# Routed-expert page loop shortened to the usual page count, with the tail under a run-time condition and the surrounding schedule re-timed

A Trainium2 kernel in Tile, reviewed for correctness before it was run.

## The reference

~~~python
import numpy as np
import jax
import jax.numpy as jnp
def _softmax(x, axis=-1):
    return jax.nn.softmax(x, axis=axis)
def _gelu(x):
    return jax.nn.gelu(x, approximate=True)
def _silu(x):
    return jax.nn.silu(x)
def _sigmoid(x):
    return jax.nn.sigmoid(x)
def _layernorm(x, axis=-1, eps=1e-05):
    m = jnp.mean(x, axis=axis, keepdims=True)
    v = jnp.var(x, axis=axis, keepdims=True)
    return (x - m) / jnp.sqrt(v + eps)
def _scatter_add(tgt, idx, src, axis=0):
    return tgt.at[idx].add(src)
def _segment_sum(src, seg, n):
    return jax.ops.segment_sum(src, seg, n)
kernel_name = 'mk_hybrid_d1_jaxref_r8_6d8276'
def setup_inputs(seed: int=0):
    np.random.seed(seed)
    _w = jnp.asarray
    def _L0_attn_a_setup():
        import jax, jax.numpy as jnp
        import numpy as np
        B, T, C = (8, 128, 256)
        def wkv(time_decay, time_first, k, v):
            w = -jnp.exp(time_decay)
            u = time_first
            b, t, c = k.shape
            k_t = jnp.transpose(k, (1, 0, 2))
            v_t = jnp.transpose(v, (1, 0, 2))
            def step(carry, kv):
                p, q, o = carry
                kt, vt = kv
                no = jnp.maximum(o, u + kt)
                A = jnp.exp(o - no)
                Bc = jnp.exp(u + kt - no)
                y = (A * p + Bc * vt) / (A * q + Bc)
                no2 = jnp.maximum(w + o, kt)
                A2 = jnp.exp(w + o - no2)
                B2 = jnp.exp(kt - no2)
                return ((A2 * p + B2 * vt, A2 * q + B2, no2), y)
            init = (jnp.zeros((b, c), k.dtype), jnp.zeros((b, c), k.dtype), jnp.full((b, c), -1e+38, k.dtype))
            _, y = jax.lax.scan(step, init, (k_t, v_t))
            return jnp.transpose(y, (1, 0, 2))
        key = jax.random.key(seed)
        k1, k2, k3, k4, k5 = jax.random.split(key, 5)
        x = jax.random.normal(k1, (B, T, C), dtype=jnp.float32)
        W_rvk = jax.random.normal(k2, (3 * C, C), dtype=jnp.float32) / np.sqrt(C).astype(np.float32)
        W_out = jax.random.normal(k3, (C, C), dtype=jnp.float32) / np.sqrt(C).astype(np.float32)
        time_decay = jax.random.normal(k4, (C,), dtype=jnp.float32) * 0.1
        time_first = jax.random.normal(k5, (C,), dtype=jnp.float32) * 0.1
        return {'x': x, 'W_rvk': W_rvk, 'W_out': W_out, 'time_decay': time_decay, 'time_first': time_first}
    _L0_attn_a_in = _L0_attn_a_setup()
    def _L0_attn_b_setup():
        import jax, jax.numpy as jnp
        import numpy as np
        B, S, HID, QK, H = (2, 256, 256, 256, 16)
        DK, DV = (QK // H, HID // H)
        EPS = 1e-05
        key = jax.random.key(seed)
        ks = jax.random.split(key, 8)
        sd = 1.0 / np.sqrt(HID)
        inp = {'x': jax.random.normal(ks[0], (B, S, HID), jnp.float32), 'wq': jax.random.normal(ks[1], (HID, QK), jnp.float32) * sd, 'bq': jnp.zeros((QK,), jnp.float32), 'wk': jax.random.normal(ks[2], (HID, QK), jnp.float32) * sd, 'bk': jnp.zeros((QK,), jnp.float32), 'wv': jax.random.normal(ks[3], (HID, HID), jnp.float32) * sd, 'bv': jnp.zeros((HID,), jnp.float32), 'wg': jax.random.normal(ks[4], (HID, HID), jnp.float32) * sd, 'bg': jnp.zeros((HID,), jnp.float32), 'wo': jax.random.normal(ks[5], (HID, HID), jnp.float32) * sd, 'bo': jnp.zeros((HID,), jnp.float32), 'gn_w': jnp.ones((HID,), jnp.float32), 'gn_b': jnp.zeros((HID,), jnp.float32), 'gamma': 1.0 - jnp.exp(jnp.linspace(-np.log(32.0), -np.log(512.0), H)).astype(jnp.float32)}
        return inp
    _L0_attn_b_in = _L0_attn_b_setup()
    def _L0_ffn_setup():
        import jax, jax.numpy as jnp
        import numpy as np
        B, T, D = (2, 128, 256)
        E, F, K = (64, 64, 4)
        S, HS = (2, 64 * 4)
        key = jax.random.key(seed)
        ks = jax.random.split(key, 9)
        s = 0.02
        f32 = jnp.float32
        return {'x': jax.random.normal(ks[0], (B, T, D), f32), 'router_w': jax.random.normal(ks[1], (D, E), f32) * s, 'router_bias': jnp.zeros((E,), f32), 'wg': jax.random.normal(ks[2], (E, D, F), f32) * s, 'wu': jax.random.normal(ks[3], (E, D, F), f32) * s, 'wd': jax.random.normal(ks[4], (E, F, D), f32) * s, 'swg': jax.random.normal(ks[5], (S, D, HS), f32) * s, 'swu': jax.random.normal(ks[6], (S, D, HS), f32) * s, 'swd': jax.random.normal(ks[7], (S, HS, D), f32) * s}
    _L0_ffn_in = _L0_ffn_setup()
    _d = {'L0_attn_a_x': _L0_attn_a_in['x'], 'L0_attn_a_W_rvk': _L0_attn_a_in['W_rvk'], 'L0_attn_a_W_out': _L0_attn_a_in['W_out'], 'L0_attn_a_time_decay': _L0_attn_a_in['time_decay'], 'L0_attn_a_time_first': _L0_attn_a_in['time_first'], 'L0_attn_b_wq': _L0_attn_b_in['wq'], 'L0_attn_b_bq': _L0_attn_b_in['bq'], 'L0_attn_b_wk': _L0_attn_b_in['wk'], 'L0_attn_b_bk': _L0_attn_b_in['bk'], 'L0_attn_b_wv': _L0_attn_b_in['wv'], 'L0_attn_b_bv': _L0_attn_b_in['bv'], 'L0_attn_b_wg': _L0_attn_b_in['wg'], 'L0_attn_b_bg': _L0_attn_b_in['bg'], 'L0_attn_b_wo': _L0_attn_b_in['wo'], 'L0_attn_b_bo': _L0_attn_b_in['bo'], 'L0_attn_b_gn_w': _L0_attn_b_in['gn_w'], 'L0_attn_b_gn_b': _L0_attn_b_in['gn_b'], 'L0_attn_b_gamma': _L0_attn_b_in['gamma'], 'L0_ffn_router_w': _L0_ffn_in['router_w'], 'L0_ffn_router_bias': _L0_ffn_in['router_bias'], 'L0_ffn_wg': _L0_ffn_in['wg'], 'L0_ffn_wu': _L0_ffn_in['wu'], 'L0_ffn_wd': _L0_ffn_in['wd'], 'L0_ffn_swg': _L0_ffn_in['swg'], 'L0_ffn_swu': _L0_ffn_in['swu'], 'L0_ffn_swd': _L0_ffn_in['swd']}
    _x0 = _d['L0_attn_a_x']
    _d['L0_attn_a_x'] = jax.random.normal(jax.random.fold_in(jax.random.key(seed), 1), (4, 1024, 256), dtype=_x0.dtype)
    del _x0
    return _d
def reference(L0_attn_a_x, L0_attn_a_W_rvk, L0_attn_a_W_out, L0_attn_a_time_decay, L0_attn_a_time_first, L0_attn_b_wq, L0_attn_b_bq, L0_attn_b_wk, L0_attn_b_bk, L0_attn_b_wv, L0_attn_b_bv, L0_attn_b_wg, L0_attn_b_bg, L0_attn_b_wo, L0_attn_b_bo, L0_attn_b_gn_w, L0_attn_b_gn_b, L0_attn_b_gamma, L0_ffn_router_w, L0_ffn_router_bias, L0_ffn_wg, L0_ffn_wu, L0_ffn_wd, L0_ffn_swg, L0_ffn_swu, L0_ffn_swd):
    def _L0_attn_a_ref(x, W_rvk, W_out, time_decay, time_first):
        import jax, jax.numpy as jnp
        import numpy as np
        B, T, C = (8, 128, 256)
        def wkv(time_decay, time_first, k, v):
            w = -jnp.exp(time_decay)
            u = time_first
            b, t, c = k.shape
            k_t = jnp.transpose(k, (1, 0, 2))
            v_t = jnp.transpose(v, (1, 0, 2))
            def step(carry, kv):
                p, q, o = carry
                kt, vt = kv
                no = jnp.maximum(o, u + kt)
                A = jnp.exp(o - no)
                Bc = jnp.exp(u + kt - no)
                y = (A * p + Bc * vt) / (A * q + Bc)
                no2 = jnp.maximum(w + o, kt)
                A2 = jnp.exp(w + o - no2)
                B2 = jnp.exp(kt - no2)
                return ((A2 * p + B2 * vt, A2 * q + B2, no2), y)
            init = (jnp.zeros((b, c), k.dtype), jnp.zeros((b, c), k.dtype), jnp.full((b, c), -1e+38, k.dtype))
            _, y = jax.lax.scan(step, init, (k_t, v_t))
            return jnp.transpose(y, (1, 0, 2))
        rvk = jnp.einsum('btc,dc->btd', x, W_rvk)
        r, v, k = jnp.split(rvk, 3, axis=-1)
        y = jax.nn.sigmoid(r) * wkv(time_decay, time_first, k, v)
        return jnp.einsum('btc,dc->btd', y, W_out)
    def _L0_attn_b_ref(x, wq, bq, wk, bk, wv, bv, wg, bg, wo, bo, gn_w, gn_b, gamma):
        import jax, jax.numpy as jnp
        import numpy as np
        B, S, HID, QK, H = (2, 256, 256, 256, 16)
        DK, DV = (QK // H, HID // H)
        EPS = 1e-05
        b, s, hid = x.shape
        h = gamma.shape[0]
        dk = wq.shape[1] // h
        dv = hid // h
        q = (x @ wq + bq).reshape(b, s, h, dk).transpose(0, 2, 1, 3)
        k = (x @ wk + bk).reshape(b, s, h, dk).transpose(0, 2, 1, 3)
        v = (x @ wv + bv).reshape(b, s, h, dv).transpose(0, 2, 1, 3)
        idx = jnp.arange(s)
        diff = idx[:, None] - idx[None, :]
        expn = jnp.maximum(diff, 0).astype(x.dtype)
        dmask = jnp.where(diff >= 0, gamma[:, None, None] ** expn, 0.0)
        scores = jnp.einsum('bhnd,bhmd->bhnm', q, k) * dmask
        ret = jnp.einsum('bhnm,bhmv->bhnv', scores, v)
        mean = ret.mean(axis=(2, 3), keepdims=True)
        var = ((ret - mean) ** 2).mean(axis=(2, 3), keepdims=True)
        norm = (ret - mean) * jax.lax.rsqrt(var + EPS)
        norm = norm * gn_w.reshape(h, dv)[None, :, None, :] + gn_b.reshape(h, dv)[None, :, None, :]
        ro = norm.transpose(0, 2, 1, 3).reshape(b, s, hid)
        gate = jax.nn.silu(x @ wg + bg)
        out = gate * ro @ wo + bo
        return out
    def _L0_ffn_ref(x, router_w, router_bias, wg, wu, wd, swg, swu, swd):
        import jax, jax.numpy as jnp
        import numpy as np
        B, T, D = (2, 128, 256)
        E, F, K = (64, 64, 4)
        S, HS = (2, 64 * 4)
        b, t, d = x.shape
        flat = x.reshape(b * t, d)
        n = flat.shape[0]
        logits = flat @ router_w
        scores = jax.nn.softmax(logits, axis=-1)
        _, topk_idx = jax.lax.top_k(logits + router_bias, K)
        topk_scores = jnp.take_along_axis(scores, topk_idx, axis=-1)
        topk_scores = topk_scores / topk_scores.sum(axis=-1, keepdims=True)
        comb = jnp.zeros((n, E), dtype=flat.dtype).at[jnp.arange(n)[:, None], topk_idx].set(topk_scores)
        g = jax.nn.silu(jnp.einsum('nd,edf->nef', flat, wg))
        u = jnp.einsum('nd,edf->nef', flat, wu)
        routed = jnp.einsum('ne,nef,efd->nd', comb, g * u, wd)
        sg = jax.nn.silu(jnp.einsum('nd,sdh->nsh', flat, swg))
        su = jnp.einsum('nd,sdh->nsh', flat, swu)
        shared = jnp.einsum('nsh,shd->nd', sg * su, swd)
        return (routed + shared).reshape(b, t, d)
    x = L0_attn_a_x
    x = x + _L0_attn_a_ref(_layernorm(x, axis=-1), L0_attn_a_W_rvk, L0_attn_a_W_out, L0_attn_a_time_decay, L0_attn_a_time_first)
    x = x + _L0_ffn_ref(_layernorm(x, axis=-1), L0_ffn_router_w, L0_ffn_router_bias, L0_ffn_wg, L0_ffn_wu, L0_ffn_wd, L0_ffn_swg, L0_ffn_swu, L0_ffn_swd)
    x = x + _L0_attn_b_ref(_layernorm(x, axis=-1), L0_attn_b_wq, L0_attn_b_bq, L0_attn_b_wk, L0_attn_b_bk, L0_attn_b_wv, L0_attn_b_bv, L0_attn_b_wg, L0_attn_b_bg, L0_attn_b_wo, L0_attn_b_bo, L0_attn_b_gn_w, L0_attn_b_gn_b, L0_attn_b_gamma)
    x = x + _L0_ffn_ref(_layernorm(x, axis=-1), L0_ffn_router_w, L0_ffn_router_bias, L0_ffn_wg, L0_ffn_wu, L0_ffn_wd, L0_ffn_swg, L0_ffn_swu, L0_ffn_swd)
    return x
_drawn_inputs = setup_inputs
def setup_inputs(seed=0):
    import zlib
    import numpy as np
    out = dict(_drawn_inputs(seed))
    spreads = {'L0_attn_b_bq': (0.0, 0.1),
     'L0_attn_b_bk': (0.0, 0.1),
     'L0_attn_b_bv': (0.0, 0.1),
     'L0_attn_b_bg': (0.0, 0.1),
     'L0_attn_b_bo': (0.0, 0.1),
     'L0_attn_b_gn_w': (1.0, 0.2),
     'L0_attn_b_gn_b': (0.0, 0.1),
     'L0_ffn_router_bias': (0.0, 0.8)}
    factors = {'L0_attn_a_time_decay': 2.845,
     'L0_attn_a_time_first': 3.613,
     'L0_ffn_router_w': 8.0,
     'L0_ffn_wg': 8.0,
     'L0_ffn_wu': 8.0,
     'L0_ffn_wd': 8.0}
    for name, (base, spread) in spreads.items():
        noise = np.random.default_rng([zlib.crc32(name.encode()), seed]).standard_normal(out[name].shape)
        drawn = base * np.exp(spread * noise) if base else spread * noise
        out[name] = jnp.asarray(drawn.astype(out[name].dtype))
    for name, factor in factors.items():
        out[name] = (out[name] * factor).astype(out[name].dtype)
    return out
~~~

## The kernel before

This version passed the check below.

Parts that the change does not touch are left out, as marked.

~~~python
from contextlib import ExitStack
import numpy as np
import concourse.bass as bass
import concourse.tile as tile
from concourse import mybir
from concourse._compat import with_exitstack
from concourse.masks import make_identity
F32 = mybir.dt.float32
BF16 = mybir.dt.bfloat16
I32 = mybir.dt.int32
U32 = mybir.dt.uint32
AF = mybir.ActivationFunctionType
ALU = mybir.AluOpType
AX = mybir.AxisListType
PSUM = bass.MemoryType.PSUM
DRAM = bass.MemoryType.DRAM
SP = mybir.EngineType.SP
P = 128
D = 256
KC = D // P
SEG = 512
TT = SEG // P
E = 64
F = 64
TOPK = 4
EPS = 1e-5
H = 16
HD = D // H
HPB = P // HD
GR = 32
NG = P // GR
CH = 128
CAP = 60.0
QS = 256
def bc(ap, axis, n):
    a = ap.unsqueeze(axis)
    shape = list(a.shape)
    shape[axis] = n
    return a.to_broadcast(shape)
def track(steps, lo, hi):
    return [(lo + (hi - lo) * n / len(steps), step) for n, step in enumerate(steps)]
def merge(*tracks):
    for _, step in sorted((s for t in tracks for s in t), key=lambda s: s[0]):
        step()
@with_exitstack
def hybrid_kernel(ctx: ExitStack, tc: tile.TileContext, a: dict, out: bass.AP):
    nc = tc.nc
    B, T, _ = a["x"].shape
    N = B * T
    NSEG = N // SEG
    SPB = T // SEG
    NS = a["swd"].shape[0] // P
    NPAGE = (N * TOPK + E * (P - 1)) // P
    NPAIR = (NPAGE + 1) // 2
    def seg_dram(t, i):
        b, s = divmod(i, SPB)
        return t[b, s * SEG : (s + 1) * SEG, :].rearrange("(t p) d -> p t d", p=P)
    const = ctx.enter_context(tc.tile_pool(name="const", bufs=1))
    dram = ctx.enter_context(tc.tile_pool(name="dram", bufs=1, space=DRAM))
    psum = ctx.enter_context(tc.tile_pool(name="psum", bufs=3, space=PSUM))
    def bank(tag, name, shape=None):
        return psum.tile(shape or [P, SEG], F32, tag=tag, bufs=dict(A=4, B=3, C=1)[tag], name=name)
    ident = const.tile([P, P], F32, name="ident")
    make_identity(nc, ident)
    eps_t = const.tile([P, 1], F32, name="eps_t")
    nc.vector.memset(eps_t, EPS)
    xs = [const.tile([P, TT, D], F32, name=f"x{i}") for i in range(NSEG)]
    nc.sync.dma_start(out=xs[0], in_=seg_dram(a["x"], 0))
    ones = const.tile([P, P], BF16, name="ones")
    nc.vector.memset(ones, 1.0)
    upper = const.tile([P, P], BF16, name="upper")
    nc.gpsimd.affine_select(
        out=upper, in_=ones, compare_op=ALU.is_ge, fill=0.0, base=-1,
        pattern=[[1, P]], channel_multiplier=-1,
    )
    experts_i = const.tile([P, E], I32, name="experts_i")
    nc.gpsimd.iota(experts_i, pattern=[[1, E]], base=0, channel_multiplier=0)
    experts = const.tile([P, E], F32, name="experts")
    nc.vector.tensor_copy(out=experts, in_=experts_i)
    none = const.tile([P, E], F32, name="none")
    nc.vector.memset(none, 0.0)
    none_b = const.tile([P, E], BF16, name="none_b")
    nc.vector.memset(none_b, 0.0)
    first_row = const.tile([P, P], BF16, name="first_row")
    nc.gpsimd.memset(first_row, 0.0)
    nc.gpsimd.memset(first_row[0:1, :], 1.0)
    pages_i = const.tile([P, 2], I32, name="pages_i")
    nc.gpsimd.iota(pages_i, pattern=[[1, 2]], base=0, channel_multiplier=2)
    pages = const.tile([P, 2], F32, name="pages")
    nc.vector.tensor_copy(out=pages, in_=pages_i)
    wr_sb = const.tile([P, KC, E], F32, name="wr_sb")
    rbias = const.tile([P, E], F32, name="rbias")
    WD = KC * 2 * F
    wx = dram.tile([E, P, WD + P], F32, name="wx")
    sent = dram.tile([NPAIR * P, 2, D], F32, name="sent")
    made = dram.tile([NPAIR * P, 2, D], F32, name="made")
    rows_sent = sent.rearrange("r j d -> (r j) d")
    rows_made = made.rearrange("r j d -> (r j) d")
    def pairs_until(i):
        return min(NPAIR, (((i + 1) * SEG * TOPK + E * (P - 1)) // P + 1) // 2)
    PACE, LAG = 2, 7.0
    big = ctx.enter_context(tc.tile_pool(name="big", bufs=1))
    def wide(n, name):
        return big.tile([P, 4 * D], F32, tag=f"wide{n}", name=name)
    def load_router():
        nc.sync.dma_start(out=wr_sb, in_=a["router_w"].rearrange("(k p) f -> p k f", p=P))
        nc.sync.dma_start(out=rbias, in_=a["router_bias"].partition_broadcast(P))
    def load_shared(what, place=wide):
        got = []
        for n, w in enumerate(("swg", "swu", "swd")):
            t = place(n, f"{what}{w}").rearrange("p (k f) -> p k f", f=a[w].shape[1])
            nc.sync.dma_start(out=t, in_=a[w].rearrange("(k p) f -> p k f", p=P))
            got.append(t)
        return got
    def clear_pages(zeros, lo, hi):
        nc.sync.dma_start(
            out=sent[lo * P : hi * P].rearrange("(c p) j d -> p c (j d)", p=P),
            in_=bc(zeros, 1, hi - lo),
        )
    def lay_out_experts():
# ... lines 121 to 132 left out
    W, Z = 2 * CH, CH - 1
    tab = dram.tile([P, H, W], F32, name="tab")
    def layernorm(pool, tiles, i, rows=None):
        n = len(tiles)
        mv = pool.tile([P, n, 2], F32, tag="ln_mv", name=f"mv_{i}")
        for t, xt in enumerate(tiles):
            st = pool.tile([P, 6], F32, tag="ln_st", name=f"st_{i}_{t}")
            nc.vector.bn_stats(out=st, in_=xt)
            nc.vector.bn_aggr(out=mv[:, t, :], in_=st)
        rstd = pool.tile([P, n], F32, tag="ln_rstd", name=f"rstd_{i}")
        nc.scalar.activation(out=rstd, in_=mv[:, :, 1], func=AF.Sqrt, bias=eps_t)
        nc.vector.reciprocal(out=rstd, in_=rstd)
        off = pool.tile([P, n], F32, tag="ln_off", name=f"off_{i}")
# ... lines 146 to 149 left out
        xn = where.tile([P, n, D], F32, tag="ln_xn", bufs=bufs, name=f"xn_{i}")
        for t, xt in enumerate(tiles):
# ... lines 152 to 154 left out
            )
        return xn
    def transposed(xn, n, xnT, i):
        for k in range(KC):
# ... lines 159 to 164 left out
    class Ffn:
        def __init__(self, name, pool, keep, deep):
# ... lines 167 to 169 left out
            self.rows = (pool, 2)
            self.end, self.room = none, None
            self.upto = self.keep.tile([P, NSEG, E], F32, tag="upto", bufs=1, name=f"upto_{name}")
        def route(self, i):
# ... lines 174 to 179 left out
            def logits():
# ... lines 181 to 188 left out
                lg = pool.tile([P, TT, E], F32, tag="lg", name=f"lg_{nm}")
                nc.scalar.copy(out=lg, in_=lp)
                st["lg"] = lg
            def pick():
                lg = st["lg"]
                sel = pool.tile([P, TT, E], F32, tag="sel", bufs=1, name=f"sel_{nm}")
                nc.vector.tensor_add(out=sel, in0=lg, in1=bc(rbias, 1, TT))
                m8 = pool.tile([P, TT, 8], F32, tag="m8", name=f"m8_{nm}")
                ix = pool.tile([P, TT, 8], U32, tag="ix", name=f"ix_{nm}")
                for t in range(TT):
                    nc.vector.max(out=m8[:, t, :], in_=sel[:, t, :])
                    nc.vector.max_index(out=ix[:, t, :], in_max=m8[:, t, :], in_values=sel[:, t, :])
                ixf = pool.tile([P, TT, TOPK], F32, tag="ixf", name=f"ixf_{nm}")
                nc.vector.tensor_copy(out=ixf, in_=ix[:, :, :TOPK])
                oh = pool.tile([P, TT, TOPK, E], BF16, tag="oh", bufs=1, name=f"oh_{nm}")
                nc.vector.tensor_tensor(
                    out=oh.rearrange("p t k e -> p (t k) e"), in0=bc(experts, 1, TT * TOPK),
                    in1=bc(ixf.rearrange("p t k -> p (t k)"), 2, E), op=ALU.is_equal,
                )
                st["oh"] = oh
            def rank():
                oh = st["oh"]
                rk = bank("B", f"rk_{nm}", [P, TT + 1, E])
                terms = []
                for k in range(TOPK):
                    for t in range(TT):
                        terms.append((rk[:, t, :], upper, oh[:, t, k, :]))
                        n = TT - t
                        terms.append((rk[:, t + 1 :, :], ones, bc(oh[:, t, k, :], 1, n)))
                room = bc(self.room if i else none_b, 1, TT + 1)
                nc.tensor.matmul(rk, lhsT=first_row, rhs=room, start=True, stop=False)
                for n, (o, l, r) in enumerate(terms):
                    nc.tensor.matmul(o, lhsT=l, rhs=r, start=False, stop=n + 1 == len(terms))
                st["rk"] = rk
            def place():
                rk, end = st["rk"], self.end
                total = rk[:, TT, :]
                def small(n, dt=F32):
                    return pool.tile([P, E], dt, tag=f"bk_{n}", bufs=1, name=f"{n}_{nm}")
                count = small("count", I32)
                nc.vector.tensor_scalar_add(out=count, in0=total, scalar1=float(P - 1))
                nc.vector.tensor_scalar(
# ... lines 231 to 234 left out
                nc.vector.tensor_copy(out=new, in_=count)
                upto = self.upto[:, i, :]
                nc.vector.tensor_tensor_scan(
                    out=upto, data0=none, data1=new,
                    initial=self.upto[:, i - 1, E - 1 : E] if i else 0.0, op0=ALU.add, op1=ALU.add,
                )
                nc.vector.tensor_sub(out=jump, in0=upto, in1=new)
                nc.vector.scalar_tensor_tensor(
                    out=jump, in0=jump, scalar=float(P), in1=end, op0=ALU.mult, op1=ALU.subtract
                )
                pos, far = (
                    pool.tile([P, TT, E], F32, tag=n, bufs=b, name=f"{n}_{nm}")
# ... lines 247 to 251 left out
                )
                nc.vector.tensor_add(out=far, in0=far, in1=bc(end, 1, TT))
                nc.vector.tensor_add(out=pos, in0=rk[:, :TT, :], in1=far)
                if i + 1 < NSEG:
# ... lines 256 to 261 left out
                    self.end = pool.tile([P, E], F32, tag="bk_end", name=f"end_{nm}")
                    nc.vector.tensor_add(out=self.end, in0=end, in1=more)
                    self.room = pool.tile([P, E], BF16, tag="bk_room", name=f"room_{nm}")
                    with nc.allow_low_precision("whole numbers from -127 to 0"):
                        nc.vector.scalar_tensor_tensor(
                            out=self.room, in0=new, scalar=-float(P), in1=total,
# ... lines 268 to 270 left out
            def of_picked(oh, v, what):
                tmp = pool.tile([P, TT, TOPK, E], F32, tag="tmp", bufs=1, name=f"{what}t_{nm}")
                nc.vector.tensor_mul(out=tmp, in0=oh, in1=bc(v, 2, TOPK))
                got = self.keep.tile([P, TT * TOPK], F32, tag=what, name=f"{what}_{nm}")
                nc.vector.tensor_reduce(
                    out=got, in_=tmp.rearrange("p t k e -> p (t k) e"), axis=AX.X, op=ALU.add
                )
                return got
            def weigh():
                row = of_picked(st["oh"], st["pos"], "row")
                to, sl, pg = (
                    self.keep.tile([P, TT * TOPK], U32, tag=n, bufs=b, name=f"{n}_{nm}")
# ... lines 283 to 289 left out
                nc.vector.tensor_scalar(
                    out=pg, in0=to, scalar1=P.bit_length() - 1, scalar2=1,
                    op0=ALU.logical_shift_right, op1=ALU.bitwise_and,
                )
# ... lines 294 to 297 left out
                nc.vector.tensor_tensor(out=to, in0=to, in1=sl, op=ALU.bitwise_or)
                nc.vector.tensor_tensor(out=to, in0=to, in1=pg, op=ALU.bitwise_or)
                st["to"] = to
                w = of_picked(st["oh"], st["lg"], "w")
                wv = w.rearrange("p (t k) -> p t k", k=TOPK)
                mx = pool.tile([P, TT], F32, tag="mx", name=f"mx_{nm}")
                nc.vector.tensor_reduce(out=mx, in_=wv, axis=AX.X, op=ALU.max)
                nc.vector.tensor_sub(out=wv, in0=wv, in1=bc(mx, 2, TOPK))
                nc.scalar.activation(out=w, in_=w, func=AF.Exp)
                sm = pool.tile([P, TT], F32, tag="sm", name=f"sm_{nm}")
                nc.vector.tensor_reduce(out=sm, in_=wv, axis=AX.X, op=ALU.add)
                nc.vector.reciprocal(out=sm, in_=sm)
                nc.vector.tensor_mul(out=wv, in0=wv, in1=bc(sm, 2, TOPK))
                self.pick[i] = dict(to=to, w=w)
            def send(t):
                for k in range(TOPK):
                    c = t * TOPK + k
                    ins = nc.gpsimd.indirect_dma_start(
                        out=rows_sent[: pairs_until(i) * 2 * P, :],
                        out_offset=bass.IndirectOffsetOnAxis(ap=st["to"][:, c : c + 1], axis=0),
                        in_=st["xn"][:, t, :], in_offset=None,
# ... lines 319 to 323 left out
                    tc.add_to_no_dep_group(group, ins.ins)
            return [norm, logits, pick, rank, place, weigh], [lambda t=t: send(t) for t in range(TT)]
        def shared(self, i):
            nm = f"{self.name}{i}"
            st = {}
            def up(c):
                if c == 0:
                    st["h"] = self.pool.tile([P, NS, SEG], F32, tag="sh", bufs=1, name=f"sh_{nm}")
# ... lines 332 to 337 left out
                            start=(k == 0), stop=(k == KC - 1),
                        )
                h = st["h"][:, c, :]
                nc.scalar.activation(out=h, in_=g, func=AF.Silu)
                nc.vector.tensor_mul(out=h, in0=u, in1=h)
            def down(q):
                o = bank("C", f"o_{nm}_{q}", [P, 2, D])
                for t in range(2):
                    s = slice((2 * q + t) * P, (2 * q + t + 1) * P)
                    for c in range(NS):
                        nc.tensor.matmul(
                            o[:, t, :], lhsT=st["h"][:, c, s], rhs=self.weights[2][:, c, :],
                            start=(c == 0), stop=(c == NS - 1),
                        )
                xt = xs[i][:, 2 * q : 2 * q + 2, :]
                nc.vector.tensor_add(out=xt, in0=o, in1=xt)
            return [lambda c=c: up(c) for c in range(NS)] + [
                lambda q=q: down(q) for q in range(TT // 2)
            ]
        def plan(self):
            before = self.pool.tile([P, 2, NSEG * E], F32, tag="tmp", bufs=1, name=f"before_{self.name}")
            nc.vector.tensor_tensor(
                out=before, in0=bc(self.upto.rearrange("p s e -> p (s e)"), 1, 2),
                in1=bc(pages, 2, NSEG * E), op=ALU.is_le,
            )
            taking = self.pool.tile([P, 2], F32, tag="taking", bufs=1, name=f"taking_{self.name}")
            nc.vector.tensor_reduce(out=taking, in_=before, axis=AX.X, op=ALU.add)
            self.owner = self.pool.tile([P, 2], I32, tag="plan", bufs=1, name=f"owner_{self.name}")
            nc.vector.tensor_copy(out=self.owner, in_=taking)
            nc.vector.tensor_scalar(
                out=self.owner, in0=self.owner, scalar1=E - 1, scalar2=None, op0=ALU.bitwise_and
            )
        def routed(self, pool):
            st = {}
            def load(p):
                nm = f"{self.name}{p}"
                _, got = nc.values_load_multi_w_load_instructions(
                    self.owner[p : p + 1, :], engines=[SP], min_val=0, max_val=E - 1,
                    skip_runtime_bounds_check_because="place() counts at most E - 1 experts",
                )
                x = pool.tile([P, 2, D], F32, tag="rx", bufs=self.deep[0], name=f"rx_{nm}")
                w = pool.tile([P, 2, WD + P], F32, tag="rw", bufs=self.deep[0], name=f"rw_{nm}")
                nc.sync.dma_start(out=x, in_=sent[p * P : (p + 1) * P])
                for j, e in enumerate(got):
                    nc.sync.dma_start(
                        out=w[:, j], in_=wx[bass.ds(e, 1)].rearrange("e p c -> p (e c)")
                    )
                st[p] = dict(x=x, w=w)
            def up(p):
                nm, s = f"{self.name}{p}", st[p]
                tp = bank("B", f"rt_{nm}", [P, KC, 2, P])
                for j in range(2):
                    for k in range(KC):
                        nc.tensor.transpose(
                            tp[:, k, j, :], s["x"][:, j, k * P : (k + 1) * P], ident
                        )
                xT = pool.tile([P, KC, 2, P], F32, tag="rxT", bufs=2, name=f"rxT_{nm}")
                nc.vector.tensor_copy(out=xT, in_=tp)
                s["xT"] = xT
            def mid(p):
                nm, s = f"{self.name}{p}", st[p]
                gu = bank("A", f"rg_{nm}", [P, 2, P])
                for j in range(2):
                    for k in range(KC):
                        nc.tensor.matmul(
                            gu[:, j, :], lhsT=s["w"][:, j, k * 2 * F : (k + 1) * 2 * F],
                            rhs=s["xT"][:, k, j, :], start=(k == 0), stop=(k == KC - 1),
                        )
                act = pool.tile([P, 2, P], F32, tag="rs", bufs=2, name=f"rs_{nm}")
                nc.scalar.activation(out=act[F:], in_=gu[:F], func=AF.Silu)
                h = pool.tile([P, 2, P], F32, tag="rh", bufs=2, name=f"rh_{nm}")
                nc.vector.tensor_mul(out=h[:F], in0=gu[F:], in1=act[F:])
                nc.scalar.copy(out=h[F:], in_=h[:F])
                s["h"] = h
            def down(p):
                nm, s = f"{self.name}{p}", st.pop(p)
                y = pool.tile([P, 2, D], F32, tag="ry", bufs=self.deep[1], name=f"ry_{nm}")
                for c in range(2):
                    r = slice(c * F, (c + 1) * F)
                    yp = bank("B", f"rp_{nm}_{c}", [P, 2, P])
                    for j in range(2):
                        nc.tensor.matmul(
                            yp[:, j, :], lhsT=s["h"][r, j, :], rhs=s["w"][r, j, WD:],
                            start=True, stop=True,
                        )
                    copy = nc.vector.tensor_copy if c and p < pairs_until(0) else nc.scalar.copy
                    copy(out=y[:, :, c * P : (c + 1) * P], in_=yp)
                nc.scalar.dma_start(out=made[p * P : (p + 1) * P], in_=y)
            def step(p):
                if p < NPAIR:
                    load(p)
                for d, f in ((2, up), (3, mid), (4, down)):
                    if 0 <= p - d < NPAIR:
                        f(p - d)
            return [lambda p=p: step(p) for p in range(NPAIR + 4)]
        def gather(self, i, pool):
            nm, s = f"{self.name}{i}", self.pick[i]
            ready = [min(NPAIR, pairs_until(i) + PACE * t) for t in range(TT)]
            got = {}
            def fetch(t):
                y = pool.tile([P, TOPK, D], F32, tag="gy", bufs=self.deep[2], name=f"gy_{nm}_{t}")
                for k in range(TOPK):
                    c = t * TOPK + k
                    nc.gpsimd.indirect_dma_start(
                        out=y[:, k, :], out_offset=None,
                        in_=rows_made[: ready[t] * 2 * P, :],
                        in_offset=bass.IndirectOffsetOnAxis(ap=s["to"][:, c : c + 1], axis=0),
                    )
                got[t] = y
            def add(t):
                for k in range(TOPK):
                    c = t * TOPK + k
                    tc.keep_in_program_order(nc.vector.scalar_tensor_tensor(
                        out=xs[i][:, t, :], in0=got[t][:, k, :], scalar=s["w"][:, c : c + 1],
                        in1=xs[i][:, t, :], op0=ALU.mult, op1=ALU.add,
                    ))
            return [lambda t=t: fetch(t) for t in range(TT)], [lambda t=t: add(t) for t in range(TT)]
        def gathers(self, pool, last=NSEG):
            out = []
            for i in range(last):
                at = pairs_until(i) + 3.5
                fetch, add = self.gather(i, pool)
                out += [track(fetch, at, at + PACE * TT), track(add, at + LAG, at + LAG + PACE * TT)]
            return out
    def stage_1(ctx: ExitStack, ffn, pf):
        pa = ctx.enter_context(tc.tile_pool(name="pa", bufs=1))
        rvk = pa.tile([P, KC, 3 * D], F32, name="rvk")
        wout = pa.tile([P, KC, D], F32, name="wout")
        w_t = pa.tile([P, KC], F32, name="w_t")
        u_t = pa.tile([P, KC], F32, name="u_t")
        nc.sync.dma_start(out=rvk, in_=a["W_rvk"].rearrange("(k p) d -> p k d", p=P))
        nc.sync.dma_start(out=w_t, in_=a["time_decay"])
        nc.sync.dma_start(out=u_t, in_=a["time_first"])
        nc.sync.dma_start(out=wout, in_=a["W_out"].rearrange("(k p) d -> p k d", p=P))
        load_router()
        ffn.weights = load_shared("f1_")
        nc.sync.dma_start(out=xs[1], in_=seg_dram(a["x"], 1))
        zeros = pa.tile([P, 2 * D], F32, name="zeros")
        nc.vector.memset(zeros, 0.0)
        done = 0
        for i in range(NSEG):
            if i > 1:
                nc.sync.dma_start(out=xs[i], in_=seg_dram(a["x"], i))
            clear_pages(zeros, done, pairs_until(i))
            done = pairs_until(i)
        w_neg = pa.tile([P, KC], F32, name="w_neg")
        nc.scalar.activation(out=w_neg, in_=w_t, func=AF.Exp)
        nc.vector.tensor_scalar_mul(out=w_t, in0=w_neg, scalar1=-1.0)
        u_cap, cap = pa.tile([P, KC], F32, name="u_cap"), pa.tile([P, 1], F32, name="cap")
# ... lines 487 to 491 left out
        def wkv(i):
            st = {}
            def norm():
                xn = layernorm(pf, [xs[i][:, t, :] for t in range(TT)], f"a{i}")
                st["xnT"] = pa.tile([P, KC, SEG], F32, tag="xnTa", bufs=2, name=f"xnT_a{i}")
                transposed(xn, TT, st["xnT"], f"a{i}")
            def project(hf, what):
                ps = bank("A", f"rvk_{i}_{hf}_{what}")
                lo = what * D + hf * P
                for k in range(KC):
                    nc.tensor.matmul(
                        ps, lhsT=rvk[:, k, lo : lo + P], rhs=st["xnT"][:, k, :],
                        start=(k == 0), stop=(k == KC - 1),
                    )
                return ps
            def work(tag, hf, width=SEG, bufs=2):
                return pa.tile([P, width], F32, tag=tag, bufs=bufs, name=f"{tag}_{i}_{hf}")
# ... lines 509 to 514 left out
            def start(t, hf, n, first):
                if i % SPB == 0:
                    nc.vector.memset(t[:, 0:1], first)
                else:
                    nc.vector.tensor_copy(out=t[:, 0:1], in_=carry[hf][n][:, SEG:])
                carry.setdefault(hf, {})[n] = t
            def weights(hf):
# ... lines 522 to 525 left out
                nc.vector.tensor_tensor_scan(
                    out=o[:, 1:], data0=w_t[:, hf : hf + 1].to_broadcast([P, SEG]), data1=k,
                    initial=o[:, 0:1], op0=ALU.add, op1=ALU.max,
                )
                nc.vector.tensor_sub(out=k, in0=k, in1=o[:, :SEG])
# ... lines 531 to 542 left out
            def sums(hf):
# ... lines 544 to 555 left out
                y = pa.tile([P, SEG], F32, tag=f"y{hf}", bufs=2, name=f"y_{i}_{hf}")
# ... lines 557 to 564 left out
            def output(h):
# ... lines 566 to 574 left out
                nc.vector.tensor_add(out=xt, in0=op, in1=xt)
            return norm, inputs, weights, sums, output
        g16 = const.tile([H, 1], F32, name="g16")
        nc.sync.dma_start(out=g16, in_=a["gamma"])
        pw16 = pf.tile([H, W], F32, tag="lg", name="pw16")
# ... lines 580 to 591 left out
        tracks = []
        for i in range(NSEG):
            norm, inputs, weights, sums, output = wkv(i)
            at = 2 * i
            tracks.append([(at - 2.9, norm)])
            for hf in range(KC):
                tracks.append([
                    (at + hf - 2 + 0.1 * n, lambda f=f, hf=hf: f(hf))
                    for n, f in ((0, inputs), (10, weights), (20, sums))
                ])
            tracks.append(track([lambda f=output, h=h: f(h) for h in range(TT // 2)], at + 1.6, at + 1.7))
            choose, send = ffn.route(i)
            tracks.append(track(choose, at + 1.8, at + 3.3))
            tracks.append(track(send, at + 3.3, at + 3.4))
            if i + 1 < NSEG:
                behind = max(0, i - NSEG + 4)
                tracks.append(track(ffn.shared(i), at + 2.2 + 2 * behind, at + 4.2 + 2 * behind))
        merge(*tracks)
        ffn.plan()
    def stage_2(ctx: ExitStack):
        pb = ctx.enter_context(tc.tile_pool(name="pb", bufs=1))
        pw = ctx.enter_context(tc.tile_pool(name="pw", bufs=2))
        NQ = T // QS
        CPQ = QS // CH
# ... lines 616 to 619 left out
        cols = {n: pb.tile([P, KC], F32, name=f"b_{n}") for n in ("bq", "bk", "bg", "gn_w", "gn_b")}
        for n, t in cols.items():
            nc.sync.dma_start(out=t, in_=a[n])
        bv_bc = pb.tile([P, D], F32, name="bv_bc")
        bo_3 = pb.tile([3, D], F32, name="bo_3")
        nc.sync.dma_start(out=bv_bc, in_=a["bv"].partition_broadcast(P))
        nc.sync.dma_start(out=bo_3, in_=a["bo"].partition_broadcast(3))
        bo_rows = pb.tile([3, D], BF16, name="bo_rows")
        part = pw.tile([3, D], BF16, tag="bo_part", bufs=1, name="bo_part")
        sums = pw.tile([3, D], F32, tag="bo_sums", bufs=1, name="bo_sums")
        nc.vector.memset(sums, 0.0)
        for n in range(3):
            with nc.allow_low_precision("the rest is in the next row"):
                nc.vector.tensor_copy(out=part, in_=bo_3)
            nc.vector.tensor_sub(out=bo_3, in0=bo_3, in1=part)
            nc.vector.scalar_tensor_tensor(
                out=sums, in0=part, scalar=ident[:3, n : n + 1], in1=sums, op0=ALU.mult, op1=ALU.add
            )
        with nc.allow_low_precision("each row is BF16"):
            nc.vector.tensor_copy(out=bo_rows, in_=sums)
        decay = pb.tile([P, H, CH], F32, name="decay")
# ... lines 641 to 644 left out
        qdec = pb.tile([P, KC, CH], F32, name="qdec")
# ... lines 646 to 653 left out
        hmask = pb.tile([P, HPB], F32, name="hmask")
# ... lines 655 to 663 left out
        odd = pb.tile([P, 2], F32, name="odd")
# ... lines 665 to 667 left out
        bq2 = pb.tile([P, KC, 2], F32, name="bq2")
        nc.vector.tensor_mul(out=bq2, in0=bc(cols["bq"], 2, 2), in1=bc(odd, 1, KC))
        stay = pb.tile([P, KC, P], F32, name="stay")
# ... lines 671 to 674 left out
        v_wide = [pb.tile([P, H // 2, 2, GR], F32, name=f"v_wide{n}") for n in range(2)]
        for t in v_wide:
            nc.gpsimd.memset(t, 0.0)
        def v_of(t):
            return bass.AP(
                tensor=t.tensor, offset=t.offset,
                ap=[list(t.ap[0]), [2 * GR, H // 2], [GR + HD, 2], [1, HD]],
            )
        hmean = pb.tile([P, HPB, HD], F32, name="hmean")
        nc.vector.tensor_scalar_mul(out=hmean, in0=bc(hmask, 2, HD), scalar1=1.0 / HD)
        def xtile(b, t):
            i, t = divmod(b * (T // P) + t, TT)
            return xs[i][:, t, :]
        def normed(b, s, what):
            xnT = pw.tile([P, KC, QS], F32, tag="xnTb", bufs=1, name=f"xnT_{what}{b}_{s}")
            tiles = [xtile(b, s * CPQ + t) for t in range(CPQ)]
            xn = layernorm(pw, tiles, f"{what}{b}_{s}")
            transposed(xn, CPQ, xnT, f"{what}{b}_{s}")
            return xnT
        def into(dst, func, bias):
            def take(m, ps):
                nc.scalar.activation(out=dst[:, m, :], in_=ps, func=func, bias=bias[:, m : m + 1])
            return take
        def project_T(take, w, xnT, name):
            for m in range(KC):
# ... lines 700 to 706 left out
        def batch(b):
            retT = pb.tile([P, KC, T], F32, tag="retT", name=f"retT_{b}")
            gT = pb.tile([P, KC, T], F32, tag="gT", name=f"gT_{b}")
            seg, ch, S = {}, {}, {}
            def enter(j):
                s, jj = divmod(j, CPQ)
                nm = f"{b}_{j}"
                if jj == 0:
                    xnT = normed(b, s, "b")
                    kT = pw.tile([P, KC, QS], F32, tag="kT", bufs=1, name=f"kT_{nm}")
                    qx = pw.tile([P, KC, CPQ, 2, CH], F32, tag="qx", bufs=1, name=f"qx_{nm}")
                    qs = pw.tile([P, KC, CPQ, CH], F32, tag="qs", name=f"qs_{nm}")
# ... lines 719 to 748 left out
                if j + 1 == T // CH:
                    return
                kp = bank("B", f"kp_{nm}", [P, D])
                for k in range(KC):
                    nc.tensor.transpose(kp[:, k * P : (k + 1) * P], kT[:, k, :], ident)
                kd = pw.tile([P, H, HD], F32, tag="kd", name=f"kd_{nm}")
# ... lines 755 to 759 left out
                new = pw.tile([P, KC, P], F32, tag="S", name=f"S_{nm}")
# ... lines 761 to 787 left out
            def decayed(j, g):
                pm = pw.tile([P, KC, 2, CH], F32, tag="pm", bufs=5, name=f"pm_{b}_{j}_{g}")
# ... lines 790 to 820 left out
            def stats():
                FM = 512
                mv = pw.tile([P, KC, 2], F32, tag="gmv", name=f"gmv_{b}")
                for k in range(KC):
                    st = pw.tile([P, T // FM, 6], F32, tag="gst", name=f"gst_{b}_{k}")
# ... lines 826 to 829 left out
                mean = pw.tile([P, KC], F32, tag="gmean", name=f"gmean_{b}")
                dev = pw.tile([P, KC], F32, tag="gdev", name=f"gdev_{b}")
                scale = pw.tile([P, KC], F32, tag="gscale", name=f"gscale_{b}")
# ... lines 833 to 846 left out
            def output(s):
# ... lines 848 to 855 left out
                for t in range(s * CPQ, (s + 1) * CPQ):
# ... lines 857 to 864 left out
                    nc.vector.tensor_add(out=xt, in0=op, in1=xt)
            return (
                [lambda j=j, g=g: part(j, g) for j in range(T // CH + 1) for g in range(NG)]
                + [stats]
                + [lambda s=s: output(s) for s in range(NQ)]
            )
        return batch
    keep = ctx.enter_context(tc.tile_pool(name="keep", bufs=NSEG))
    pf = ctx.enter_context(tc.tile_pool(name="pf", bufs=2))
    f1 = Ffn("f1_", pf, keep, (4, 2, 4))
    f2 = Ffn("f2_", pf, keep, (6, 4, 6))
    def right(name):
        return tc.tile_pool(name=name, bufs=2, side="right", reuse_waits="tile")
    LAST = NSEG - 1
    BATCH = 24
    FIRST = pairs_until(0) + 14
    with ExitStack() as held:
        with right("turned1") as pt, ExitStack() as inner:
            f1.turned = lambda i: pt.tile([P, KC, SEG], F32, tag="xnT", bufs=3, name=f"xnT_f1_{i}")
            with ExitStack() as own:
                stage_1(own, f1, pf)
            pr = inner.enter_context(right("pr1"))
            pg = held.enter_context(tc.tile_pool(name="pg", bufs=2))
            batch = stage_2(held)
            batches = []
            for b in range(B):
                at = FIRST + b * BATCH
                batches += track(batch(b), at, at + BATCH)
            steps, gathers = track(f1.routed(pr), 0, NPAIR + 4), f1.gathers(pg)
            end = NPAIR + 4
            merge(
                steps,
                track(f1.shared(LAST), 0.5, 30),
                *([s for s in t if s[0] < end] for t in gathers),
                [s for s in batches if s[0] < end],
            )
        with right("turned") as pt:
            f2.turned = lambda i: pt.tile([P, KC, SEG], F32, tag="xnT", bufs=5, name=f"xnT_f2_{i}")
            f2.rows = (pt, 3)
            f2.weights = load_shared(
                "f2_", lambda n, name: pt.tile([P, 4 * D], F32, tag=f"w{n}", bufs=1, name=name)
            )
            beside = []
            ROUTE = BATCH / 3
            for i in range(NSEG - SPB):
                at = end + i * ROUTE
                choose, send = f2.route(i)
                beside.append(track(choose + send, at, at + ROUTE))
                if i < 2 * SPB:
                    beside.append(track(f2.shared(i), at + 1.5 * ROUTE, at + 3.5 * ROUTE))
            merge(
                *([s for s in t if s[0] >= end] for t in gathers),
                [s for s in batches if s[0] >= end],
                *beside,
            )
            held.close()
            last = []
            for n, i in enumerate(range(NSEG - SPB, NSEG)):
                choose, send = f2.route(i)
                last.append(track(choose + send, n, n + 1))
            fill = []
            for i in range(2 * SPB, 3 * SPB):
                fill += f2.shared(i)
            merge(*last, track(fill, 0.2, SPB + 0.5))
            f2.plan()
            with tc.tile_pool(name="pr2", bufs=2, reuse_waits="tile") as pr:
                side = []
                for i in range(3 * SPB, NSEG):
                    side += f2.shared(i)
                gathers = f2.gathers(pr)
                for i in range(NSEG):
                    store = lambda i=i: nc.sync.dma_start(out=seg_dram(out, i), in_=xs[i])
                    gathers.append([(max(gathers[2 * i + 1][-1][0], NPAIR) + 0.1, store)])
                merge(track(f2.routed(pr), 0, NPAIR + 4), track(side, 0.5, NPAIR), *gathers)
def _columns(v):
    return np.ascontiguousarray(v.reshape(-1, P).T)
def _layout(i):
    A, Bn, F = "L0_attn_a_", "L0_attn_b_", "L0_ffn_"
    def flat(w):
        return np.ascontiguousarray(w.transpose(1, 0, 2).reshape(w.shape[1], -1))
    return {
        "x": i[A + "x"],
        "W_rvk": np.ascontiguousarray(i[A + "W_rvk"].T),
        "W_out": np.ascontiguousarray(i[A + "W_out"].T),
        "time_decay": _columns(i[A + "time_decay"]),
        "time_first": _columns(i[A + "time_first"]),
        "wq": i[Bn + "wq"],
        "wk": i[Bn + "wk"],
        "wv": i[Bn + "wv"],
        "wg_b": i[Bn + "wg"],
        "wo": i[Bn + "wo"],
        "bq": _columns(i[Bn + "bq"]),
        "bk": _columns(i[Bn + "bk"]),
        "bg": _columns(i[Bn + "bg"]),
        "gn_w": _columns(i[Bn + "gn_w"]),
        "gn_b": _columns(i[Bn + "gn_b"]),
        "bv": i[Bn + "bv"],
        "bo": i[Bn + "bo"],
        "gamma": i[Bn + "gamma"].reshape(-1, 1),
        "router_w": i[F + "router_w"],
        "router_bias": i[F + "router_bias"],
# ... lines 966 to 972 left out
def kernel(**inputs):
# ... lines 974 to 977 left out
    for name, v in _layout({k: np.asarray(v) for k, v in inputs.items()}).items():
        v = np.ascontiguousarray(v)
        arrays[f"in_{name}_dram"] = v
        args[name] = nc.dram_tensor(
# ... lines 982 to 984 left out
    out = nc.dram_tensor("out_0_dram", shape, F32, kind="ExternalOutput").ap()
    with tile.TileContext(nc) as tc:
        hybrid_kernel(tc, args, out)
    r = run_bass_kernel_spmd(nc, [arrays], core_ids=[0])
    return r.results[0]["out_0_dram"]
~~~

## The change

The worst case of 96 page pairs is rarely reached, so the unconditional routed-expert loop now covers `MOST` = 82 pairs. The remaining pairs run inside `tc.If(n > 2 * MOST)`, where `n` is the page total read from `self.upto`. Gathers for segments whose pages may lie beyond `MOST` are moved behind that block. `end` becomes `MOST + 4`, so the work that follows the loop starts earlier.

~~~diff
--- before.py
+++ after.py
@@ -51,8 +51,9 @@
     SPB = T // SEG
     NS = a["swd"].shape[0] // P
     NPAGE = (N * TOPK + E * (P - 1)) // P
     NPAIR = (NPAGE + 1) // 2
+    MOST = min(NPAIR, (N * TOPK // P + E // 2 + 4) // 2)
     def seg_dram(t, i):
         b, s = divmod(i, SPB)
         return t[b, s * SEG : (s + 1) * SEG, :].rearrange("(t p) d -> p t d", p=P)
     const = ctx.enter_context(tc.tile_pool(name="const", bufs=1))
@@ -361,14 +362,23 @@
                 in1=bc(pages, 2, NSEG * E), op=ALU.is_le,
             )
             taking = self.pool.tile([P, 2], F32, tag="taking", bufs=1, name=f"taking_{self.name}")
             nc.vector.tensor_reduce(out=taking, in_=before, axis=AX.X, op=ALU.add)
+            self.used = self.pool.tile([P, 1], I32, tag="used", bufs=1, name=f"used_{self.name}")
+            nc.vector.tensor_copy(out=self.used, in_=self.upto[:, NSEG - 1, E - 1 :])
             self.owner = self.pool.tile([P, 2], I32, tag="plan", bufs=1, name=f"owner_{self.name}")
             nc.vector.tensor_copy(out=self.owner, in_=taking)
             nc.vector.tensor_scalar(
                 out=self.owner, in0=self.owner, scalar1=E - 1, scalar2=None, op0=ALU.bitwise_and
             )
-        def routed(self, pool):
+        def rest(self, pool):
+            n = nc.values_load(
+                self.used[0:1, 0:1], min_val=0, max_val=2 * NPAIR,
+                skip_runtime_bounds_check_because="place() counts at most NPAGE pages",
+            )
+            with tc.If(n > 2 * MOST):
+                merge(track(self.routed(pool, MOST, NPAIR), 0, 1))
+        def routed(self, pool, lo, hi):
             st = {}
             def load(p):
                 nm = f"{self.name}{p}"
                 _, got = nc.values_load_multi_w_load_instructions(
@@ -423,17 +433,18 @@
                     copy = nc.vector.tensor_copy if c and p < pairs_until(0) else nc.scalar.copy
                     copy(out=y[:, :, c * P : (c + 1) * P], in_=yp)
                 nc.scalar.dma_start(out=made[p * P : (p + 1) * P], in_=y)
             def step(p):
-                if p < NPAIR:
+                if p < hi:
                     load(p)
                 for d, f in ((2, up), (3, mid), (4, down)):
-                    if 0 <= p - d < NPAIR:
+                    if lo <= p - d < hi:
                         f(p - d)
-            return [lambda p=p: step(p) for p in range(NPAIR + 4)]
+            return [lambda p=p: step(p) for p in range(lo, hi + 4)]
         def gather(self, i, pool):
             nm, s = f"{self.name}{i}", self.pick[i]
-            ready = [min(NPAIR, pairs_until(i) + PACE * t) for t in range(TT)]
+            late = pairs_until(i) > MOST
+            ready = [NPAIR if late else min(MOST, pairs_until(i) + PACE * t) for t in range(TT)]
             got = {}
             def fetch(t):
                 y = pool.tile([P, TOPK, D], F32, tag="gy", bufs=self.deep[2], name=f"gy_{nm}_{t}")
                 for k in range(TOPK):
@@ -452,11 +463,13 @@
                         in1=xs[i][:, t, :], op0=ALU.mult, op1=ALU.add,
                     ))
             return [lambda t=t: fetch(t) for t in range(TT)], [lambda t=t: add(t) for t in range(TT)]
         def gathers(self, pool, last=NSEG):
-            out = []
+            out, behind = [], MOST + 4
             for i in range(last):
                 at = pairs_until(i) + 3.5
+                if pairs_until(i) > MOST:
+                    at, behind = behind, behind + PACE * TT
                 fetch, add = self.gather(i, pool)
                 out += [track(fetch, at, at + PACE * TT), track(add, at + LAG, at + LAG + PACE * TT)]
             return out
     def stage_1(ctx: ExitStack, ffn, pf):
@@ -889,16 +902,17 @@
             batches = []
             for b in range(B):
                 at = FIRST + b * BATCH
                 batches += track(batch(b), at, at + BATCH)
-            steps, gathers = track(f1.routed(pr), 0, NPAIR + 4), f1.gathers(pg)
-            end = NPAIR + 4
+            end = MOST + 4
+            steps, gathers = track(f1.routed(pr, 0, MOST), 0, end), f1.gathers(pg)
             merge(
                 steps,
                 track(f1.shared(LAST), 0.5, 30),
                 *([s for s in t if s[0] < end] for t in gathers),
                 [s for s in batches if s[0] < end],
             )
+            f1.rest(pr)
         with right("turned") as pt:
             f2.turned = lambda i: pt.tile([P, KC, SEG], F32, tag="xnT", bufs=5, name=f"xnT_f2_{i}")
             f2.rows = (pt, 3)
             f2.weights = load_shared(
@@ -933,10 +947,15 @@
                     side += f2.shared(i)
                 gathers = f2.gathers(pr)
                 for i in range(NSEG):
                     store = lambda i=i: nc.sync.dma_start(out=seg_dram(out, i), in_=xs[i])
-                    gathers.append([(max(gathers[2 * i + 1][-1][0], NPAIR) + 0.1, store)])
-                merge(track(f2.routed(pr), 0, NPAIR + 4), track(side, 0.5, NPAIR), *gathers)
+                    gathers.append([(gathers[2 * i + 1][-1][0] + 0.1, store)])
+                merge(
+                    track(f2.routed(pr, 0, MOST), 0, end), track(side, 0.5, MOST),
+                    *([s for s in t if s[0] < end] for t in gathers),
+                )
+                f2.rest(pr)
+                merge(*([s for s in t if s[0] >= end] for t in gathers))
 def _columns(v):
     return np.ascontiguousarray(v.reshape(-1, P).T)
 def _layout(i):
     A, Bn, F = "L0_attn_a_", "L0_attn_b_", "L0_ffn_"
~~~

## The check

The check is the build for the chip, then a run in the instruction-level simulator with its race detector on. The run must end, and the outputs must be finite and agree with the reference within bounds. The ways it can end:

A. it passes
B. a data race: two accesses to the same memory (SBUF, PSUM or DRAM) that nothing orders, a PSUM bank conflict among them
C. a semaphore race: a wait that different increments can meet, or an increment or clear that is not ordered with a wait and can change what the wait sees
D. deadlock or hang: instructions wait on each other for ever, whether the build finds the cycle, the simulator stops, or the run times out
E. NaN or inf turns up in an output or on the way
F. wrong values: finite, but they differ from the reference by more than the check allows
G. a read of memory that was never written or still holds another tile's data, or an access out of bounds
H. the build refuses the kernel: no space, an operand or instruction that the hardware rules do not allow, or a check of the builder such as low-precision accumulation
I. the chip stops the program with an error

## The review, before the run

**Constants.** N = 4096, NSEG = 8, SPB = 2, NPAGE = 191, NPAIR = 96, MOST = min(96, 164 // 2) = 82. `pairs_until(i)` is 40, 48, 56, 64, 72, 80, 88, 96, so only segments 6 and 7 are late. `end` falls from 100 to 86.

**Emission order on `xs` (least trusted).** Dependencies follow the order in which the code emits accesses, so the `merge` times decide what a reader of `xs[i]` sees.
- `FIRST` is 54 and `BATCH` is 24, and neither moves with `end`. The four batches span 54–78, 78–102, 102–126 and 126–150.
- Each batch has 9·4 + 1 + 4 = 41 steps. Its `output(s)` steps, which do `tensor_add(out=xt, in0=op, in1=xt)`, are steps 37 to 40. For batch 2 the first of them falls at 102 + 24·37/41 = 123.7.
- The second FFN's routing is placed by `at = end + i * ROUTE` with ROUTE = 8, and its first step is `norm`, the layernorm of segment i.
- Before, the starts were 100, 108, 116, 124, 132, 140. Segments 2 and 4 need batches 1 and 2, finished by 102 and 126, which left margins of 14 and 6.
- Now the starts are 86, 94, 102, 110, 118, 126. Segment 2 is still legal: batch 1's last output is at 101.4. Segment 4 is not: its `norm` is emitted at 118, and batch 2 first updates `xs[4]` at 123.7.

`f2.route(4)` therefore normalises `xs[4]` without the attention contribution. Logits, top-4 choice, weights, rows sent and `xnT` for the shared experts all derive from that stale value. The later attention add is ordered behind the read as a plain write-after-read, so no race is reported. The result is finite: 512 of 4096 tokens get an FFN of the wrong input. Top-4 choices with a router scaled by 8 will differ for many of them, well beyond rounding. Segment 5 starts at 126, after batch 2's last output at 125.4.

**Other ordering, safe.**
- First-FFN gathers still precede their readers: segment 5's last add is at 96.5 and segment 7's at 107, while batches 2 and 3 start at 102 and 126.
- `fetch` for segment 5 declares 80, 82, 82, 82 pairs. `down(79)` is emitted at 83 and `down(81)` at 85, before the fetches at 83.5 and 85.5.
- Output stores follow the last add; `side` ends by 82, before the stores of segments 6 and 7.

**Conditional block.**
- `routed(lo, hi)` gives each pair exactly one `load`, `up`, `mid` and `down` in 0..81 and again in 82..95.
- `self.used` is a whole number copied to I32. If n ≤ 164, every used page is below pair 82; otherwise the tail runs. Late gathers declare all 96 pairs, but their indices reach only used rows, so never-written rows of `made` are not fetched.
- `sent` is cleared for all 96 pairs, so padding rows are finite.

**Slots.**
- `gy` has 4 slots in the first FFN. Across the block exactly 4 tiles are live (4.2, 4.3, 5.0, 5.1), and all fetches before it have slots.
- After it, segments 5 and 6 interleave: fetch 6.0 at 86 precedes add 4.2 at 86.5, whose slot it needs. Adds and fetches keep the same FIFO order, and adds run on another engine, so this should only stall. It would be a cycle only if `keep_in_program_order` also bound adds behind Pool work.
- PSUM tags A and B are used inside the block while batch 1 is in flight. The hidden `part` body leaves a small doubt.
- `used` costs one small tile, and `pr` stays open around `rest`.

**Numerics.** The arithmetic of each page is unchanged.

Chances: A 4%, B 2%, C 1%, D 8%, E 1%, F 75%, G 3%, H 5%, I 1%.

Forecast: F

## The result

The version gave wrong values.

~~~text
output 0 (4, 1024, 256): relative error 1.129e-01 (under 2e-2 is asked for); farthest at (2, 130, 217): 17.855310440063477 for -6.6427226066589355
~~~

## The repair

A later version passed the same check. Against the failing version:

~~~diff
--- before.py
+++ after.py
@@ -107,21 +107,21 @@
         nc.sync.dma_start(out=wr_sb, in_=a["router_w"].rearrange("(k p) f -> p k f", p=P))
         nc.sync.dma_start(out=rbias, in_=a["router_bias"].partition_broadcast(P))
     def load_shared(what, place=wide):
         got = []
         for n, w in enumerate(("swg", "swu", "swd")):
             t = place(n, f"{what}{w}").rearrange("p (k f) -> p k f", f=a[w].shape[1])
             nc.sync.dma_start(out=t, in_=a[w].rearrange("(k p) f -> p k f", p=P))
             got.append(t)
         return got
-    def clear_pages(zeros, lo, hi):
+    def clear_pages(rows, zeros, lo, hi):
         nc.sync.dma_start(
-            out=sent[lo * P : hi * P].rearrange("(c p) j d -> p c (j d)", p=P),
+            out=rows[lo * P : hi * P].rearrange("(c p) j d -> p c (j d)", p=P),
             in_=bc(zeros, 1, hi - lo),
         )
     def lay_out_experts():
         for k in range(KC):
             for j, w in enumerate((a["wg"], a["wu"])):
                 c = (k * 2 + j) * F
                 nc.sync.dma_start(
                     out=wx[:, :, c : c + F],
                     in_=w[k * P : (k + 1) * P, :].rearrange("p (e f) -> e p f", f=F),
@@ -485,20 +485,22 @@
         load_router()
         ffn.weights = load_shared("f1_")
         nc.sync.dma_start(out=xs[1], in_=seg_dram(a["x"], 1))
         zeros = pa.tile([P, 2 * D], F32, name="zeros")
         nc.vector.memset(zeros, 0.0)
         done = 0
         for i in range(NSEG):
             if i > 1:
                 nc.sync.dma_start(out=xs[i], in_=seg_dram(a["x"], i))
-            clear_pages(zeros, done, pairs_until(i))
+            clear_pages(sent, zeros, done, pairs_until(i))
             done = pairs_until(i)
+        if MOST < NPAIR:
+            clear_pages(made, zeros, MOST, NPAIR)
         w_neg = pa.tile([P, KC], F32, name="w_neg")
         nc.scalar.activation(out=w_neg, in_=w_t, func=AF.Exp)
         nc.vector.tensor_scalar_mul(out=w_t, in0=w_neg, scalar1=-1.0)
         u_cap, cap = pa.tile([P, KC], F32, name="u_cap"), pa.tile([P, 1], F32, name="cap")
         nc.vector.tensor_scalar(
             out=u_cap, in0=u_t, scalar1=-1.0, scalar2=CAP, op0=ALU.mult, op1=ALU.add
         )
         nc.vector.memset(cap, CAP)
         carry = {}
@@ -913,25 +915,26 @@
             )
             f1.rest(pr)
         with right("turned") as pt:
             f2.turned = lambda i: pt.tile([P, KC, SEG], F32, tag="xnT", bufs=5, name=f"xnT_f2_{i}")
             f2.rows = (pt, 3)
             f2.weights = load_shared(
                 "f2_", lambda n, name: pt.tile([P, 4 * D], F32, tag=f"w{n}", bufs=1, name=name)
             )
             beside = []
-            ROUTE = BATCH / 3
+            ROUTE = BATCH / SPB
             for i in range(NSEG - SPB):
-                at = end + i * ROUTE
+                b, s = divmod(i, SPB)
+                at = max(end, FIRST + (b + 1) * BATCH) + s * ROUTE
                 choose, send = f2.route(i)
                 beside.append(track(choose + send, at, at + ROUTE))
                 if i < 2 * SPB:
-                    beside.append(track(f2.shared(i), at + 1.5 * ROUTE, at + 3.5 * ROUTE))
+                    beside.append(track(f2.shared(i), at + ROUTE, at + 1.8 * ROUTE))
             merge(
                 *([s for s in t if s[0] >= end] for t in gathers),
                 [s for s in batches if s[0] >= end],
                 *beside,
             )
             held.close()
             last = []
             for n, i in enumerate(range(NSEG - SPB, NSEG)):
                 choose, send = f2.route(i)
~~~

## Which parts matter

Each of these was run through the same check:

- only the part of the repair at lines 922 to 924 (from `ROUTE = BATCH / 3`) of the failing version: deadlocked ("DeadlockException: Deadlock detected! / Tile sh_f2_2_10225 (needed by I-10232, InstActivation from kernel.py::342) is waiting for a slot of tag 'sh' of pool 'pf' (bufs=1); all of that tag's slots are held by sh_f2_1_9974. / Tile sc_3_0_0_10501 (needed by I-10505, InstMatmult from kernel.py::796) is waiting for a slot of tag 'A' of pool 'psum' (bufs=4); all of that tag's slots are held by g_f2_2_0_10226, g_f2_2_1_10373, u_f2_2_0_10227, u_f2_2_1_10374.")
- only the part of the repair at lines 928 to 928 (from `beside.append(track(f2.shared(i), at + 1.5 * ROUTE, at + 3.5 * ROUTE))`) of the failing version: gave wrong values, as before
- the repair without its part at lines 922 to 924 (from `ROUTE = BATCH / 3`) of the failing version: gave wrong values, as before
- the repair without its part at lines 928 to 928 (from `beside.append(track(f2.shared(i), at + 1.5 * ROUTE, at + 3.5 * ROUTE))`) of the failing version: deadlocked ("DeadlockException: Deadlock detected! / Tile sh_f2_2_10226 (needed by I-10233, InstActivation from kernel.py::342) is waiting for a slot of tag 'sh' of pool 'pf' (bufs=1); all of that tag's slots are held by sh_f2_1_9975. / Tile sc_3_0_0_10502 (needed by I-10506, InstMatmult from kernel.py::798) is waiting for a slot of tag 'A' of pool 'psum' (bufs=4); all of that tag's slots are held by g_f2_2_0_10227, g_f2_2_1_10374, u_f2_2_0_10228, u_f2_2_1_10375.")

## Why

**Fault.** The change sets `end = MOST + 4`, which is 86 instead of 100. It leaves `FIRST + b * BATCH` (54 + 24b) alone. Two families of steps share `xs[i]` across these clocks: the batches' output steps add the attention result to it, and `f2.route(i)` normalises it. The second family is placed by `at = end + i * ROUTE` with ROUTE = 8, so it moved 14 units earlier and the batches did not move.

Tile takes dependencies from the order in which code emits accesses, and `merge` sorts by these times.
- Batch 2 holds segments 4 and 5 and spans 102–126 in 41 steps. Its four output steps are steps 37 to 40, at about 123.7, 124.2, 124.8 and 125.4. The first two cover segment 4.
- `f2.route(4)` has ten steps from 86 + 32 = 118, and `norm` is the first. It therefore reads `xs[4]` before the attention add is emitted. Before the change it was at 132.
- Segment 2 starts at 102 after batch 1's last output at about 101.4. Segment 5 starts at 126 after about 125.4. Only segment 4 crosses.

So the normalised rows of segment 4, its routing weights and the rows it sends come from an `x` without the attention term. The add is ordered behind the read as a write-after-read, so nothing races. The farthest element, (2, 130, 217), is token 130 of batch 2, which lies in segment 4. The message gives one position, so it does not prove that every bad element lies there.

**Repair, lines 922 to 924.** `at = max(end, FIRST + (b + 1) * BATCH) + s * ROUTE` starts the route of each batch's first segment no earlier than the end of that batch. With `ROUTE = BATCH / SPB` = 12 the starts are 86, 98, 102, 114, 126 and 138. Segment 4 now reads at 126, after its last add. This cures the fault. The repair without these lines still gave wrong values.

**Line 928** does not touch the values: alone it left them wrong. It is needed: both runs with lines 922 to 924 and without it deadlocked. With the old factors, `shared(1)` has its four `up` steps at 116, 120, 124 and 128 and its two `down` steps at 132 and 136. `shared(2)` has its first two `up` steps at 120 and 124.
- In code order the waiter, the first write of `sh_f2_2`, comes before the last two `up` steps and both `down` steps of the holder, `sh_f2_1`.
- By 124 the first two `up` steps of `shared(2)` hold all four A banks (`g_f2_2_0`, `u_f2_2_0`, `g_f2_2_1`, `u_f2_2_1`). Their Silu cannot write, for want of the `sh` slot.
- `sc_3_0_0` belongs to batch 3, which starts at 126. The message shows it waiting for A, so the last `up` of `shared(1)`, at 128, queues behind it. That `up` must run before the `down` steps can free the slot.

With `at + ROUTE, at + 1.8 * ROUTE` the last `up` of `shared(1)` is at 114.8. Only one `up` of `shared(2)` (at 114, two banks) precedes it; the next is at 115.6. The overlap remains, but the cycle does not.

**`clear_pages(made, zeros, MOST, NPAIR)`** is not the cure: with it and line 928 but without lines 922 to 924 the values stayed wrong. It writes the pairs of `made` that stay unwritten when the `tc.If` is not taken. The failing version drew no complaint about them. Whether the other two parts pass without it is not run. The runs do not show whether the conditional tail was taken.

## On a chip

Yes: the program itself normalises `xs[4]` before the attention add, and every ordering built from that program keeps it so, which would give finite wrong outputs with no error. This rests on the code and the simulator's values; no chip run is shown.

## The review in hindsight

The review found the fault and chose the right letter. The deciding step was to put both clocks side by side: "`FIRST` is 54 and `BATCH` is 24, and neither moves with `end`", and then to compare the `f2.route(i)` starts with the times of the batches' output steps. Segment 4 came out as 118 against 123.7, with segments 2 and 5 still legal, and the farthest wrong element lies in segment 4.

It also said why no race would be reported: the late add is an ordered write-after-read. The suspicions it left open (the `gy` order, PSUM inside the conditional block) did not stop the failing version, and the never-written rows of `made`, which it judged safe, drew no complaint. It proposed no repair, and did not look at how closely the `shared` tracks overlap on the single `sh` slot, which, with the four A banks, decided whether this re-timed route could be built.

## What to carry to other kernels

When emission order is decided by sorting numeric times, changing one anchor can swap a reader and a writer that hang on different anchors. Tile then faithfully orders the wrong program and the race detector stays silent. For each shared tile, list the time of the last write and of the next read after the change, and tie the reader's start to the writer's end as the repair does. Then recount slots and banks for overlapping tracks, since the corrected timing alone deadlocked here over the one `sh` slot and four A banks.
